# A change to a kernel

A Trainium2 kernel in raw Bass. Each change is traced through the code before it is run; then its result is given, and at the end why.

## The inputs

From the reference program:

~~~python
kernel_name = 'mk_adj_preln_d4_adj_r2_d5c449'
~~~

The reference program's inputs, by name, type and shape:

~~~text
x: float32 [8192, 64]
adj: float32 [8192, 8192]
L0_gnn_u: float32 [8192, 64]
L1_gnn_W: float32 [64, 128]
L2_gnn_t: float32 [1]
L3_gnn_W0: float32 [64, 64]
L3_gnn_b0: float32 [64]
L3_gnn_W1: float32 [64, 64]
L3_gnn_b1: float32 [64]
L3_gnn_W2: float32 [64, 64]
L3_gnn_b2: float32 [64]
~~~

## The kernel

This version passes the check below.

~~~python
from contextlib import ExitStack
import concourse.bass as bass
from concourse import mybir
P = 128
N = 8192
D = 64
TILES = N // P
BT = 8
BLOCK = BT * P
BLOCKS = N // BLOCK
SUMS_POOL = (2, 6)
SUMS_DVE = (0, 3, 5)
ST = 4
CHUNK = 512
PASSES = 6
LINEAR = {2: 0, 4: 1, 5: 2, 6: 3}
NORM = {1: 0, 2: 1, 3: 2}
DIRECT = (3, 7)
SPLIT = [k for k in range(BT) if k not in DIRECT]
KEEP_FROM = 0.1
KEEP_SCALE = 1.0 / 0.9
EPS = 1e-5
TURN_H_AT, PE_AT = 0, 2
STEPS_AT = {1: (5, 6, 7), 2: (3, 4, 5), 3: (5, 6, 7), 4: (3, 4, 5), 5: (3, 4, 5), 6: (3, 4, 5)}
ALU = mybir.AluOpType
ACT = mybir.ActivationFunctionType
AX = mybir.AxisListType.X
F32 = mybir.dt.float32
F32R = mybir.dt.float32r
def bodies_before(s, r):
    if s == 1:
        return BLOCKS * r
    return BLOCKS * BLOCKS + (s - 2) * (BLOCKS * (BLOCKS + 1) // 2) + r * (r + 1) // 2
def squares_before(s, r):
    if s == 3:
        return r * (r - 1) // 2
    return BLOCKS * (BLOCKS - 1) // 2 + (s - 4) * (BLOCKS * (BLOCKS + 1) // 2) + r * (r + 1) // 2
def square_splits_before(s, r):
    return (s - 4) * (BLOCKS * (BLOCKS + 1) // 2) + r * (r + 1) // 2
def paired_before(r):
    return r * (r - 1) // 2
def static(r):
    return isinstance(r, int)
def in_register(eng, value, top=1 << 14):
    if static(value):
        return value
    return eng.snap(eng.to_reg(value), donate=True, min_val=0, max_val=top)
def place(eng, s, r):
    return r if s % 2 else in_register(eng, BLOCKS - 1 - r, BLOCKS - 1)
def row_blocks(eng, row):
    row(0, 0)
    with eng.Fori(0, BLOCKS // 2 - 1) as i:
        row(eng.snap(2 * i + 1), 1)
        row(eng.snap(2 * i + 2), 0)
    row(BLOCKS - 1, 1)
class Body:
    def __init__(self, s, g, b, c, q, rb, jb, j, paired, corner):
        self.s, self.rb, self.jb, self.j, self.paired, self.corner = s, rb, jb, j, paired, corner
        self.loaded = g
        self.squared = b
        self.split = c
        self.summed = q
def bodies(eng, s, r, run):
    g = bodies_before(s, r)
    b = squares_before(s, r) if s >= 3 else 0
    c = square_splits_before(s, r) if s >= 4 else 0
    q = paired_before(r) if s == 1 else 0
    g, b, c, q = [v if static(v) else eng.snap(v) for v in (g, b, c, q)]
    rb = place(eng, s, r)
    run(Body(s, g, b, c, q, rb, rb, r, False, True))
    if s == 1 and not (static(r) and r == BLOCKS - 1):
        with eng.Fori(r + 1, BLOCKS) as j:
            run(Body(s, (BLOCKS - 1) * r + j, 0, 0, q, rb, j, j, False, False))
    if not (static(r) and r == 0):
        with eng.Fori(0, r) as j:
            jb = place(eng, s, j)
            run(Body(s, (BLOCKS - 1) * r + BLOCKS + j if s == 1 else g + 1 + j,
                     b + j if s == 3 else b + 1 + j, c + 1 + j, q + j if s == 1 else 0, rb, jb, j, s < PASSES, False))
def half(s):
    return slice(0, D) if s % 2 else slice(D, 2 * D)
def build(nc, x_d, adj_d, u_d, w2_d, wl_d, eye_d, out_d):
    with ExitStack() as ctx:
        def sb(name, shape, dt=F32):
            return ctx.enter_context(nc.sbuf_tensor(name, shape, dt))
        def sem(name):
            return ctx.enter_context(nc.semaphore(name))
        adj = sb("adj", [P, BT, BLOCK])
        hi = sb("hi", [P, BT, BLOCK], F32R)
        lo = sb("lo", [P, BT, BLOCK], F32R)
        h = sb("h", [P, TILES, 2 * D])
        x = sb("x", [P, TILES, D])
        partial = sb("partial", [P, N])
        stat_two = sb("stat_two", [P, ST, 2, P], F32R)
        stat_one = sb("stat_one", [P, ST, 2, P], F32R)
        stat_raw = sb("stat_raw", [P, ST, P])
        tall = sb("tall", [P, BLOCK])
        lhs = sb("lhs", [P, BLOCK])
        w2 = sb("w2", [P, 2 * D])
        wl = sb("wl", [D + 1, 3, D])
        eye = sb("eye", [P, P])
        ones = sb("ones", [P, P], F32R)
        ones_raw = sb("ones_raw", [P, P])
        sum_pool = sb("sum_pool", [P, BLOCK])
        sum_dve = lhs
        zeros = sb("zeros", [P, P], F32R)
        xc = sb("xc", [P, BT, D])
        xsq = sb("xsq", [P, BT, D])
        degree_inv = sb("degree_inv", [P, TILES])
        rsum, mneg, vsum, var, std, r0, nt, rstd = [
            sb(name, [P, BT]) for name in ("rsum", "mneg", "vsum", "var", "std", "r0", "nt", "rstd")]
        ps = ctx.enter_context(nc.psum_tensor("ps", [P, 8 * CHUNK], F32))
        acc = [ps[:, 0:BLOCK], ps[:, BLOCK:2 * BLOCK]]
        one_acc, two_acc = acc
        degree = ps[:, 2 * BLOCK:3 * BLOCK]
        lin_two = ps[:, 2 * BLOCK:3 * BLOCK]
        lin = ps[:, 2 * BLOCK:2 * BLOCK + CHUNK]
        turned = ps[:, 3 * BLOCK:4 * BLOCK]
        adj_loaded = [sem(f"adj_loaded{k}") for k in range(BT)]
        x_loaded = sem("x_loaded")
        u_loaded = sem("u_loaded")
        weights_loaded = sem("weights_loaded")
        used = sem("used")
        copied = sem("copied")
        split = sem("split")
        squared = sem("squared")
        square_hi = sem("square_hi")
        square_split = sem("square_split")
        staged = sem("staged")
        stage_step = sem("stage_step")
        acc_taken_act = sem("acc_taken_act")
        acc_taken_dve = sem("acc_taken_dve")
        tall_half = sem("tall_half")
        h_copied = sem("h_copied")
        h_turned = sem("h_turned")
        tall_turned = sem("tall_turned")
        lhs_ready = sem("lhs_ready")
        lin_done = sem("lin_done")
        h_ready = sem("h_ready")
        added_pool = sem("added_pool")
        added_dve = sem("added_dve")
        degree_done = sem("degree_done")
        var_ready = sem("var_ready")
        std_ready = sem("std_ready")
        step = sem("step")
        out_ready = sem("out_ready")
        stored = sem("stored")
        def row_done(s, r):
            return BT * bodies_before(s, r + 1) + BT
        def cols(rb):
            return bass.ds(rb * BLOCK, BLOCK)
        def before(s, r):
            if static(r) and r == 0:
                return (s - 1, BLOCKS - 1, 1)
            return (s, r - 1, None)
        block = ctx.enter_context(nc.Block())
        @block.sync
        def _(sp):
            def load(o):
                for k in range(BT):
                    tile = in_register(sp, o.rb * TILES + o.jb * BT + k, BLOCKS * TILES - 1)
                    free = BT * o.loaded + k + 1
                    if o.s <= 2:
                        before = o.summed if o.s == 1 else paired_before(BLOCKS)
                        slots, added = (SUMS_POOL, added_pool) if k in SUMS_POOL else (SUMS_DVE, added_dve)
                        sums = in_register(sp, len(slots) * before + slots.index(k) + 1) if k in slots else None
                        sp.wait_ge(split, free)
                        if k in slots and (o.s == 1 or static(o.j) and o.j == 0 and o.corner):
                            sp.wait_ge(added, sums)
                    elif o.s == 3 or o.s == 4 and static(o.j) and o.j == 0 and o.corner or k in DIRECT:
                        sp.wait_ge(used, free)
                    else:
                        sp.wait_ge(square_split, len(SPLIT) * o.split + SPLIT.index(k) + 1)
                    sp.dma_start(adj[:, k, :], adj_d[tile]).then_inc(adj_loaded[k], 16)
            for s in range(1, PASSES + 1):
                row_blocks(sp, lambda r, parity, s=s: bodies(sp, s, r, load))
        @block.gpsimd
        def _(pool):
            def stage(o):
                s, own = o.s, half(o.s)
                pool.sem_clear(stage_step)
                if s == 1 and not o.paired:
                    if static(o.rb) and o.rb == 0:
                        pool.wait_ge(h_ready, o.j + 1)
                elif o.corner and static(o.j) and o.j == 0:
                    pool.wait_ge(h_ready, BLOCKS * s)
                elif o.paired:
                    pool.wait_ge(h_ready, BLOCKS * s + o.j + 1)
                steps = 0
                for k in range(BT):
                    pool.wait_ge(used, BT * o.loaded + BT - ST + k + 1)
                    tile = h[:, bass.ds(o.jb * BT + k, 1), :].rearrange("p a c -> p (a c)")
                    if s >= 4 and k in DIRECT:
                        nc.gpsimd.tensor_copy(stat_raw[:, k % ST, :] if o.paired else stat_raw[:, k % ST, own],
                                              tile if o.paired else tile[:, own]).then_inc(staged, 1)
                        continue
                    if s == 3:
                        src, a, b = tile[:, own], stat_two[:, k % ST, 0, 0:D], stat_two[:, k % ST, 0, D:2 * D]
                    elif o.paired:
                        src, a, b = tile, stat_two[:, k % ST, 0, :], stat_two[:, k % ST, 1, :]
                    else:
                        src, a, b = tile[:, own], stat_one[:, k % ST, 0, own], stat_one[:, k % ST, 1, own]
                    nc.gpsimd.tensor_copy(a, src).then_inc(stage_step, 1)
                    steps += 1
                    if s == 3 and o.paired:
                        nc.gpsimd.tensor_copy(stat_raw[:, k % ST, :], tile).then_inc(stage_step, 1)
                        steps += 1
                    pool.wait_ge(stage_step, steps)
                    nc.gpsimd.tensor_tensor(b, src, a.bitcast(F32), ALU.subtract).then_inc(staged, 1)
                    if s == 1 and o.paired and k in SUMS_POOL:
                        pool.wait_ge(adj_loaded[k], 16 * o.loaded + 16)
                        pool.wait_ge(acc_taken_dve, o.rb)
                        pool.wait_ge(added_pool, len(SUMS_POOL) * (o.summed + 1) + SUMS_POOL.index(k))
                        nc.gpsimd.tensor_tensor(sum_pool[:, :], sum_pool[:, :], adj[:, k, :],
                                                ALU.add).then_inc(added_pool, 1)
            def fill(half_tiles, value):
                nc.gpsimd.memset(half_tiles.bitcast(F32), value).then_inc(stage_step, 1)
            for s in range(1, PASSES + 1):
                if s in (1, 2, 5, 6):
                    pool.sem_clear(stage_step)
                    other = half(s + 1)
                    if s > 1:
                        pool.wait_ge(used, row_done(s - 1, BLOCKS - 1))
                    fill(stat_one[:, :, 0, other], 1.0 if s == 1 else 0.0)
                    fill(stat_one[:, :, 1, other], 0.0)
                    pool.wait_ge(stage_step, 2)
                row_blocks(pool, lambda r, parity, s=s: bodies(pool, s, r, stage))
            for r in range(BLOCKS):
                rb = place(pool, PASSES, r)
                pool.wait_ge(out_ready, r + 1)
                pool.dma_start(out_d[:, rb * BT:rb * BT + BT, :], x[:, rb * BT:rb * BT + BT, :]).then_inc(stored, 16)
            pool.wait_ge(stored, 16 * BLOCKS)
        @block.tensor
        def _(pe):
            def products(out, st, k, moving, start=False):
                for m in moving:
                    for c in range(0, BLOCK, CHUNK):
                        last = nc.tensor.matmul(out[:, c:c + CHUNK], st, m[:, k, c:c + CHUNK], start=start, stop=False,
                                                skip_group_check=True)
                    start = False
                return last
            def clear(out, whole):
                for c in range(0, BLOCK, P if whole else CHUNK):
                    nc.tensor.matmul(out[:, c:c + P], zeros[:, :], zeros[:, :], start=c % CHUNK == 0, stop=False,
                                     skip_group_check=True)
            def multiply(o, parity, steps):
                s, own = o.s, half(o.s)
                for k in range(BT):
                    pe.wait_ge(staged, BT * o.loaded + k + 1)
                    start = o.corner and k == 0
                    if s <= 3:
                        pe.wait_ge(split, BT * o.loaded + BT + k + 1)
                    elif k in DIRECT:
                        pe.wait_ge(squared, BT * o.squared + k + 1)
                    else:
                        pe.wait_ge(square_split, len(SPLIT) * o.split + len(SPLIT) + SPLIT.index(k) + 1)
                    if s == 3:
                        last = products(one_acc, stat_two[:, k % ST, 0, :], k, (hi, lo), start)
                        if o.paired:
                            pe.wait_ge(squared, BT * o.squared + k + 1)
                            last = products(two_acc, stat_raw[:, k % ST, :], k, (adj,))
                    elif s >= 4 and k in DIRECT:
                        if o.paired:
                            last = products(acc[parity], stat_raw[:, k % ST, :], k, (adj,))
                        else:
                            last = products(acc[parity][own, :], stat_raw[:, k % ST, own], k, (adj,))
                    else:
                        out = acc[parity] if s > 1 else two_acc if o.paired else one_acc
                        st = stat_two if o.paired else stat_one
                        products(out, st[:, k % ST, 0, :], k, (hi, lo), start)
                        last = products(out, st[:, k % ST, 1, :], k, (hi,))
                        if s == 1 and o.paired and k not in SUMS_POOL + SUMS_DVE:
                            last = products(degree, ones[:, :], k, (hi, lo))
                    last.then_inc(used, 1)
                    for do in steps.get(k, ()):
                        do()
            def turn_h(r):
                pe.wait_ge(h_copied, r + 1)
                pe.wait_ge(tall_half, BLOCKS + r)
                for t in range(BT):
                    last = nc.tensor.transpose(turned[:, t * P:(t + 1) * P], lhs[:, t * P:(t + 1) * P], eye[:, :])
                last.then_inc(h_turned, 1)
            def turn_sums(s, r):
                pe.wait_ge(acc_taken_dve, (s - 1) * BLOCKS + r + 1)
                pe.wait_ge(tall_half, (s - 1) * BLOCKS + r + 1)
                for t in range(BT):
                    last = nc.tensor.transpose(turned[:, t * P:(t + 1) * P], tall[:, t * P:(t + 1) * P], eye[:, :])
                last.then_inc(tall_turned, 1)
            def linear(s, r):
                w, to, n = (w2[:, :], lin_two, 2 * D) if s == 2 else (wl[:, LINEAR[s] - 1, :], lin, D)
                src = tall[:, :] if s == 2 else lhs[0:D + 1, :]
                if s > 2:
                    pe.wait_ge(acc_taken_dve, BLOCKS * (s - 1) + r + 1)
                else:
                    pe.wait_ge(lhs_ready, r + 1)
                    pe.wait_ge(tall_half, BLOCKS + r + 1)
                for t in range(BT):
                    last = nc.tensor.matmul(to[:, t * n:(t + 1) * n], src[:, t * P:(t + 1) * P], w, start=True, stop=True)
                last.then_inc(lin_done, 1)
            def steps_behind(s, r):
                if s in (1, 3):
                    return {PE_AT: [lambda: turn_sums(s, r)]}
                if s == 2:
                    return {TURN_H_AT: [lambda: turn_h(r)], PE_AT: [lambda: linear(s, r)]}
                return {PE_AT: [lambda: linear(s, r)]}
            pe.wait_ge(used, BT)
            pe.wait_ge(split, BT)
            pe.wait_ge(weights_loaded, 48)
            for s in range(1, PASSES + 1):
                def row(r, parity, s=s):
                    first = static(r) and r == 0
                    rows = BLOCKS * (s - 1) + r
                    if s > 1 or not first:
                        ago = 0 if s in (1, 3) or first else 1
                        pe.wait_ge(acc_taken_dve, rows - ago)
                        if s not in (2, 3, PASSES) or first and s != 3:
                            pe.wait_ge(acc_taken_act, rows - ago - (BLOCKS if s > 2 else 0))
                        elif s == 3 and not first:
                            pe.wait_ge(acc_taken_act, BLOCKS + r)
                    if s in (1, 3):
                        clear(two_acc, first)
                    if s == 1:
                        clear(degree, first)
                    behind = {} if first else steps_behind(*before(s, r)[:2])
                    bodies(pe, s, r, lambda o: multiply(o, parity, behind if o.corner else {}))
                    if s == 1 and not first:
                        pe.wait_ge(added_pool, len(SUMS_POOL) * (paired_before(r + 1) + 1))
                        pe.wait_ge(added_dve, len(SUMS_DVE) * (paired_before(r + 1) + 1))
                        products(degree, ones_raw[:, :], 0, (sum_pool[:, :].unsqueeze(1),
                                                             sum_dve[:, :].unsqueeze(1))).then_inc(degree_done, 1)
                row_blocks(pe, row)
                for do in [do for _, dos in sorted(steps_behind(s, BLOCKS - 1).items()) for do in dos]:
                    do()
        @block.scalar
        def _(act):
            act.dma_start(x[:, :, :], x_d).then_inc(x_loaded, 16)
            act.dma_start(partial[:, 0:TILES * D].rearrange("p (t d) -> p t d", d=D), u_d).then_inc(u_loaded, 16)
            act.dma_start(w2[:, :], w2_d).then_inc(weights_loaded, 16)
            act.dma_start(wl[:, :, :], wl_d).then_inc(weights_loaded, 16)
            act.dma_start(eye[:, :], eye_d).then_inc(weights_loaded, 16)
            def root(n):
                act.wait_ge(var_ready, n + 1)
                nc.scalar.activation(std[:, :], var[:, :], ACT.Sqrt).then_inc(std_ready, 1)
            def square(o, k):
                nc.scalar.activation(adj[:, k, :], adj[:, k, :], ACT.Square).then_inc(squared, 1)
            def square_behind(o, k):
                act.wait_ge(split, BT * o.loaded + BT + k + 1)
                square(o, k)
            def prepare(o, steps):
                s = o.s
                if s == 1 and static(o.rb) and o.rb == 0:
                    root(o.j)
                for k in range(BT):
                    act.wait_ge(adj_loaded[k], 16 * o.loaded + 16)
                    if s <= 3:
                        act.wait_ge(used, BT * o.loaded + k + 1)
                        nc.scalar.activation(hi[:, k, :], adj[:, k, :], ACT.Copy).then_inc(copied, 1)
                        if s == 3 and o.paired and k >= 1:
                            square_behind(o, k - 1)
                    else:
                        square(o, k)
                    for do in steps.get(k, ()):
                        do()
                if s == 3 and o.paired:
                    square_behind(o, BT - 1)
            def take(s, r, parity):
                rb = place(act, s, r)
                done = in_register(act, row_done(s, r))
                to = partial[half(s + 1), cols(rb)]
                n = (BLOCKS if s == 2 else 2 * BLOCKS) + r
                if s == 2:
                    act.wait_ge(h_turned, r + 1)
                    nc.scalar.activation(tall[D:2 * D, :], turned[D:2 * D, :], ACT.Copy).then_inc(tall_half, 1)
                    return
                act.wait_ge(used, done)
                if s == 1:
                    nc.scalar.activation(tall[:, :], one_acc, ACT.Copy).then_inc(tall_half, 1)
                    nc.scalar.activation(to, two_acc[half(2), :], ACT.Copy).then_inc(acc_taken_act, 1)
                elif s == 3:
                    nc.scalar.activation(tall[D:2 * D, :], one_acc[D:2 * D, :], ACT.Copy).then_inc(tall_half, 1)
                    nc.scalar.activation(to, two_acc[half(4), :], ACT.Copy).then_inc(acc_taken_act, 1)
                elif s < PASSES:
                    nc.scalar.activation(to, acc[parity][half(s + 1), :], ACT.Copy).then_inc(acc_taken_act, 1)
            def copy_h(r):
                rb = place(act, 2, r)
                act.wait_ge(h_ready, 2 * BLOCKS)
                act.wait_ge(tall_half, BLOCKS + r)
                nc.scalar.activation(lhs[:, :].rearrange("p (t c) -> p t c", t=BT), h[:, bass.ds(rb * BT, BT), :],
                                     ACT.Copy).then_inc(h_copied, 1)
            def steps_behind(s, r, parity):
                steps = {}
                if s == 2:
                    steps[TURN_H_AT] = [lambda: copy_h(r)]
                steps.setdefault(STEPS_AT[s][0], []).append(lambda: take(s, r, parity))
                if s in NORM:
                    steps.setdefault(STEPS_AT[s][2], []).append(lambda: root(BLOCKS * (1 + NORM[s]) + r))
                return steps
            for s in range(1, PASSES + 1):
                def row(r, parity, s=s):
                    behind = {}
                    if s > 1 or not (static(r) and r == 0):
                        behind = steps_behind(*before(s, r)[:2], 1 - parity)
                    bodies(act, s, r, lambda o: prepare(o, behind if o.corner else {}))
                row_blocks(act, row)
        @block.vector
        def _(dve):
            count = [0]
            def begin():
                dve.sem_clear(step)
                count[0] = 0
            def link(ins):
                count[0] += 1
                ins.then_inc(step, 1)
                dve.wait_ge(step, count[0])
            def wide(v):
                return v[:, :].unsqueeze(2).broadcast_to([P, BT, D])
            def norm_begin(xb):
                link(nc.vector.tensor_reduce(rsum[:, :], xb, AX, ALU.add))
                link(nc.vector.tensor_scalar(mneg[:, :], rsum[:, :], -1.0 / D, None, ALU.mult))
                link(nc.vector.tensor_tensor(xc[:, :, :], xb, wide(mneg), ALU.add))
                link(nc.vector.tensor_tensor(xsq[:, :, :], xc[:, :, :], xc[:, :, :], ALU.mult))
                link(nc.vector.tensor_reduce(vsum[:, :], xsq[:, :, :], AX, ALU.add))
                nc.vector.tensor_scalar(var[:, :], vsum[:, :], 1.0 / D, EPS, ALU.mult, ALU.add).then_inc(var_ready, 1)
            def norm_end(n, hb, keep=None):
                dve.wait_ge(std_ready, n + 1)
                link(nc.vector.reciprocal(r0[:, :], std[:, :]))
                link(nc.vector.tensor_tensor(nt[:, :], r0[:, :], r0[:, :], ALU.mult))
                link(nc.vector.tensor_tensor(nt[:, :], nt[:, :], var[:, :], ALU.mult))
                link(nc.vector.tensor_scalar(nt[:, :], nt[:, :], -0.5, 1.5, ALU.mult, ALU.add))
                link(nc.vector.tensor_tensor(rstd[:, :], r0[:, :], nt[:, :], ALU.mult))
                if keep is None:
                    nc.vector.scalar_tensor_tensor(hb, xc[:, :, :], 0.0, wide(rstd), ALU.max,
                                                   ALU.mult).then_inc(h_ready, 1)
                    return
                link(nc.vector.scalar_tensor_tensor(xsq[:, :, :], xc[:, :, :], 0.0, wide(rstd), ALU.max, ALU.mult))
                link(nc.vector.tensor_scalar(xc[:, :, :], keep, KEEP_FROM, KEEP_SCALE, ALU.is_ge, ALU.mult))
                nc.vector.tensor_tensor(hb, xsq[:, :, :], xc[:, :, :], ALU.mult).then_inc(h_ready, 1)
            nc.vector.memset(zeros[:, :].bitcast(F32), 0.0).then_inc(used, BT)
            nc.vector.memset(ones[:, :].bitcast(F32), 1.0).then_inc(split, BT)
            nc.vector.memset(ones_raw[:, :], 1.0).then_inc(square_split, len(SPLIT))
            dve.wait_ge(square_split, len(SPLIT))
            dve.sem_inc(added_pool, len(SUMS_POOL))
            dve.sem_inc(added_dve, len(SUMS_DVE))
            dve.sem_inc(degree_done, 1)
            dve.wait_ge(x_loaded, 16)
            dve.wait_ge(u_loaded, 16)
            def prepare(o, steps):
                s = o.s
                if s == 1 and static(o.rb) and o.rb == 0:
                    begin()
                    norm_begin(x[:, bass.ds(o.j * BT, BT), :])
                    norm_end(o.j, h[:, bass.ds(o.j * BT, BT), half(1)],
                             keep=partial[:, bass.ds(o.j * BT * D, BT * D)].rearrange("p (t d) -> p t d", d=D))
                for k in range(BT):
                    if s <= 3:
                        dve.wait_ge(copied, BT * o.loaded + k + 1)
                        nc.vector.tensor_tensor(lo[:, k, :], adj[:, k, :], hi[:, k, :].bitcast(F32),
                                                ALU.subtract).then_inc(split, 1)
                        if s == 1 and o.paired and k in SUMS_DVE:
                            dve.wait_ge(added_dve, len(SUMS_DVE) * (o.summed + 1) + SUMS_DVE.index(k))
                            nc.vector.tensor_tensor(sum_dve[:, :], sum_dve[:, :], adj[:, k, :],
                                                    ALU.add).then_inc(added_dve, 1)
                    elif k in SPLIT:
                        n = len(SPLIT) * o.split + SPLIT.index(k) + 1
                        dve.wait_ge(squared, BT * o.squared + k + 1)
                        dve.wait_ge(used, BT * o.loaded + k + 1)
                        nc.vector.tensor_scalar(hi[:, k, :], adj[:, k, :], 1.0, None, ALU.mult).then_inc(square_hi, 1)
                        dve.wait_ge(square_hi, n)
                        nc.vector.tensor_tensor(lo[:, k, :], adj[:, k, :], hi[:, k, :].bitcast(F32),
                                                ALU.subtract).then_inc(square_split, 1)
                    for do in steps.get(k, ()):
                        do()
            def steps_behind(s, r, parity):
                def names():
                    rb = place(dve, s, r)
                    tiles = bass.ds(rb * BT, BT)
                    return rb, x[:, tiles, :], h[:, tiles, half(s)], h[:, tiles, half(s + 1)]
                def take():
                    rb = place(dve, s, r)
                    own = partial[half(s), cols(rb)]
                    begin()
                    dve.wait_ge(used, row_done(s, r))
                    if s == 1:
                        dve.wait_ge(tall_half, r + 1)
                        dve.wait_ge(degree_done, r + 1)
                        nc.vector.memset(sum_pool[:, :], 0.0)
                        nc.vector.memset(sum_dve[:, :], 0.0)
                        link(nc.vector.tensor_tensor(tall[0:D, :], tall[0:D, :], two_acc[0:D, :], ALU.add))
                        nc.vector.tensor_tensor(tall[D:2 * D, :], tall[D:2 * D, :], degree[D:2 * D, :],
                                                ALU.add).then_inc(acc_taken_dve, 1)
                    elif s == 2:
                        nc.vector.tensor_tensor(tall[0:D, :], acc[parity][half(2), :], own,
                                                ALU.add).then_inc(lhs_ready, 1)
                        nc.vector.tensor_scalar(partial[half(3), cols(rb)], acc[parity][half(3), :], 1.0, None,
                                                ALU.mult).then_inc(acc_taken_dve, 1)
                    elif s == 3:
                        if static(r):
                            dve.wait_ge(h_turned, BLOCKS)
                            link(nc.vector.memset(lhs[D:D + 1, :], 1.0))
                        nc.vector.tensor_tensor(tall[0:D, :], one_acc[0:D, :], own, ALU.add).then_inc(acc_taken_dve, 1)
                    else:
                        nc.vector.tensor_tensor(lhs[0:D, :], acc[parity][half(s), :], own,
                                                ALU.add).then_inc(acc_taken_dve, 1)
                def middle():
                    rb, xb, own, nxt = names()
                    tiles = bass.ds(rb * BT, BT)
                    sums = turned.rearrange("p (t c) -> p t c", t=BT)
                    lint = lin.rearrange("p (t c) -> p t c", t=BT)
                    if s == 1:
                        dve.wait_ge(tall_turned, r + 1)
                        link(nc.vector.tensor_tensor(xb, sums[:, :, 0:D], xb, ALU.add))
                        link(nc.vector.tensor_scalar(degree_inv[:, tiles].unsqueeze(2), sums[:, :, D:D + 1], 1.0, None,
                                                     ALU.max))
                        link(nc.vector.reciprocal(degree_inv[:, tiles], degree_inv[:, tiles]))
                        norm_begin(xb)
                    elif s == 2:
                        dve.wait_ge(lin_done, r + 1)
                        two = lin_two.rearrange("p (t c) -> p t c", t=BT)
                        link(nc.vector.tensor_tensor(xc[:, :, :], two[:, :, 0:D],
                                                     degree_inv[:, tiles].unsqueeze(2).broadcast_to([P, BT, D]), ALU.mult))
                        link(nc.vector.tensor_tensor(xc[:, :, :], two[:, :, D:2 * D], xc[:, :, :], ALU.add))
                        link(nc.vector.scalar_tensor_tensor(xb, xc[:, :, :], 0.0, xb, ALU.max, ALU.add))
                        norm_begin(xb)
                    elif s == 3:
                        dve.wait_ge(tall_turned, BLOCKS + r + 1)
                        link(nc.vector.tensor_reduce(xc[:, :, :], turned.rearrange("p (t a c) -> p t c a", t=BT, a=2),
                                                     AX, ALU.add))
                        link(nc.vector.tensor_tensor(xsq[:, :, :], xc[:, :, :], own, ALU.mult))
                        link(nc.vector.tensor_reduce(rsum[:, :], xsq[:, :, :], AX, ALU.add))
                        link(nc.vector.tensor_scalar(mneg[:, :], rsum[:, :], -0.01, 1.0, ALU.mult, ALU.add))
                        link(nc.vector.scalar_tensor_tensor(xb, own, -0.1, xb, ALU.mult, ALU.add))
                        link(nc.vector.tensor_tensor(xb, xb, wide(mneg), ALU.add))
                        norm_begin(xb)
                    elif s < PASSES:
                        dve.wait_ge(lin_done, LINEAR[s] * BLOCKS + r + 1)
                        nc.vector.tensor_scalar(nxt, lint, 1.0, None, ALU.mult).then_inc(h_ready, 1)
                    else:
                        dve.wait_ge(lin_done, LINEAR[s] * BLOCKS + r + 1)
                        nc.vector.tensor_tensor(xb, lint, xb, ALU.add).then_inc(out_ready, 1)
                def end():
                    rb, xb, own, nxt = names()
                    norm_end(BLOCKS * (1 + NORM[s]) + r, nxt)
                steps = {}
                for at, do in zip(STEPS_AT[s], (take, middle, end) if s in NORM else (take, middle)):
                    steps.setdefault(at, []).append(do)
                return steps
            for s in range(1, PASSES + 1):
                def row(r, parity, s=s):
                    behind = {}
                    if s > 1 or not (static(r) and r == 0):
                        behind = steps_behind(*before(s, r)[:2], 1 - parity)
                    bodies(dve, s, r, lambda o: prepare(o, behind if o.corner else {}))
                row_blocks(dve, row)
            for _, dos in sorted(steps_behind(PASSES, BLOCKS - 1, 1).items()):
                for do in dos:
                    do()
def kernel(x, adj, L0_gnn_u, L1_gnn_W, L2_gnn_t, L3_gnn_W0, L3_gnn_b0, L3_gnn_W1, L3_gnn_b1, L3_gnn_W2, L3_gnn_b2):
    import numpy as np
    import concourse.bacc as bacc
    from concourse.bass_utils import run_bass_kernel_spmd
    def rows_on_partitions(a):
        return np.ascontiguousarray(np.asarray(a).reshape(TILES, P, D).transpose(1, 0, 2))
    weights = [(L3_gnn_W0, L3_gnn_b0), (L3_gnn_W1, L3_gnn_b1), (L3_gnn_W2, L3_gnn_b2)]
    w2 = np.zeros((2 * D, 2 * D), np.float32)
    w2[0:D, 0:D] = np.asarray(L1_gnn_W)[:, D:].T
    w2[D:, D:] = np.asarray(L1_gnn_W)[:, 0:D].T
    arrays = {
        "x_in": rows_on_partitions(x),
        "adj_in": np.ascontiguousarray(np.asarray(adj).reshape(BLOCKS, BLOCK, TILES, P).transpose(0, 2, 3, 1)).reshape(
            BLOCKS * TILES, P, BLOCK),
        "u_in": rows_on_partitions(L0_gnn_u),
        "w2_in": w2,
        "wl_in": np.ascontiguousarray(np.stack([np.concatenate([np.asarray(w).T, np.asarray(b)[None, :]], axis=0)
                                                for w, b in weights], axis=1)),
        "eye_in": np.eye(P, dtype=np.float32),
    }
    nc = bacc.Bacc("TRN2", target_bir_lowering=False, num_devices=1)
    aps = [nc.dram_tensor(name, a.shape, mybir.dt.from_np(a.dtype), kind="ExternalInput").ap()
           for name, a in arrays.items()]
    out = nc.dram_tensor("out", (P, TILES, D), F32, kind="ExternalOutput").ap()
    build(nc, *aps, out)
    r = run_bass_kernel_spmd(nc, [arrays], core_ids=[0])
    return np.ascontiguousarray(r.results[0]["out"].transpose(1, 0, 2)).reshape(N, D)
~~~

## The check

Each version is built for the chip and then run in the instruction-level simulator with its race detector on. The run must end, and the outputs must be finite and agree with the reference within bounds. A version can fail by a data race, a semaphore race, a deadlock, NaN or inf, wrong values, a read of memory that it has not written, or a refusal by the build. The simulator fills memory that was never written with NaN and refuses most reads of bytes that still belong to an earlier tile.

## Change 1, to the kernel above

~~~diff
--- before.py
+++ after.py
@@ -20,7 +20,7 @@
 KEEP_FROM = 0.1
 KEEP_SCALE = 1.0 / 0.9
 EPS = 1e-5
-TURN_H_AT, PE_AT = 0, 2
+TURN_H_AT, PE_AT = 0, 0
 STEPS_AT = {1: (5, 6, 7), 2: (3, 4, 5), 3: (5, 6, 7), 4: (3, 4, 5), 5: (3, 4, 5), 6: (3, 4, 5)}
 ALU = mybir.AluOpType
 ACT = mybir.ActivationFunctionType
~~~

### Trace

1. The diff has one hunk: `TURN_H_AT, PE_AT = 0, 2` becomes `0, 0`. `PE_AT` is read only in the tensor block's `steps_behind`. It moves `turn_sums` (passes 1 and 3; `turned`, banks 6-7; `tall_turned`) and `linear` (passes 2, 4, 5, 6; `lin`/`lin_two`, banks 4-5; `lin_done`) from after k=2 to after k=0 of the next row's corner body. `TURN_H_AT` keeps the value 0 and is used by PE and by ACT.

2. Pass 1 first. Could `turn_sums(1, r)` after k=0 block on work that needs PE at k=1 or k=2? It waits for `acc_taken_dve >= r + 1` and `tall_half >= r + 1`. At the start of row r+1, `ago = 0`, so PE has already waited for `acc_taken_dve >= r + 1`. The DVE `take` that gives it comes after its own wait `tall_half >= r + 1`. Both waits are therefore already met at k=0.

3. Does that row-start wait itself resolve, with r=0 and row 1 having g = 8? DVE `take` sits after k=5 and needs `copied` up to 8*8+6 = 70. ACT's copy of k needs `used >= 64 + k + 1`. Row 0 ends with `used` = 8 + 64 = 72 = `row_done(1, 0)`, enough for all eight k. `degree_done >= 1` is met by the initial `sem_inc`. The row proceeds.

4. Does the earlier transpose race on `turned` or `tall`? The reader of `turned` for row r-1 is DVE `middle` at k=6 of row r. `acc_taken_dve` for row r is raised by DVE in row r+1, after that read was waited on through `link`. The next write of `tall` by ACT waits for `used >= row_done`, raised by matmuls that PE issues after these transposes; PE matmuls start and complete in program order by the Trainium skill's TensorE page. Pass 1 is ordered.

5. At the end of pass 1, the loop over `steps_behind(1, 7).items()` runs `turn_sums(1, 7)` before pass 2. It does not depend on the key's value. Row 0 of pass 2 has `behind = {}` on PE.

6. Pass 2, `steps_behind(2, r)` on PE is the literal `{TURN_H_AT: [lambda: turn_h(r)], PE_AT: [lambda: linear(s, r)]}`. With both names equal to 0 the keys coincide. A Python dict literal with a repeated key keeps the last value, so the result is `{0: [linear]}`. The `turn_h` entry is gone. Is it called from anywhere else? The tail loop after the pass uses the same dict, so it also holds only `linear(2, 7)`. No call to `turn_h` remains.

7. Which waits depended on it? `last.then_inc(h_turned, 1)` is in `turn_h` alone, so `h_turned` stays 0. ACT's `take` for s == 2 has `act.wait_ge(h_turned, r + 1)`, and pass 3's DVE `take` has `dve.wait_ge(h_turned, BLOCKS)`.

8. Trip through pass 2, row 1, with steps behind of row 0. ACT at k=0 runs `copy_h(0)`: `h_ready >= 16` is reached from eight initial norms plus the eight `end` steps of pass 1, the last at k=7 in pass 2 row 0; `tall_half >= 8` holds. At k=3 ACT enters `take(2, 0)` and waits for `h_turned >= 1`, which never comes. Thus `tall_half` stays at 8.

9. PE after k=0 runs `linear(2, 0)`. `lhs_ready >= 1` can be raised by DVE's `take` at k=3, since it needs only `used >= row_done(2, 0)`. Then `pe.wait_ge(tall_half, BLOCKS + r + 1)` asks for 9. ACT raises it only past its blocked wait. PE stops there, DVE stops at `lin_done >= 1` or on `copied`, and Pool and SP run out of `used` and `split`.

10. Could a race be met before this? ACT's write of `lhs` in `copy_h` follows `h_ready >= 16`, after DVE's last memset of `sum_dve` and its `link` chain. DVE's write of `tall[0:D]` in pass 2 waits for `used` past row 0, behind `turn_sums(1, 7)` on PE. Neither is opened by the move. No operand or shape changes, so no hardware rule on operands or shapes is newly engaged.

11. Weighing: pass 1 should run correctly, and pass 2 row 1 should stop on every schedule, because the colliding dict keys drop `turn_h` and leave `h_turned` without an incrementer. The forecast is a hang with ACT on `h_turned >= 1` and PE on `tall_half >= 9`.

Verdict before the run: it deadlocks (chance of passing: 2 in 100).

### Result

The version deadlocked.

~~~text
DeadlockException: Deadlock detected!
simulate(): machine quiescent with 39 timeline(s) still parked — deadlock:
  core 0 I-14012: parked on SemWait { wait: SyncWait { sync_type: semaphore, id: 123, ant_name: Some("h_turned"), wait_mode: sem_ge_reg, wait_value: None, wait_reg: Some("Activation_tmp_13952") }, receive_overhead_ns: 8 }
  core 0 I-16296: parked on SemWait { wait: SyncWait { sync_type: semaphore, id: 112, ant_name: Some("copied"), wait_mode: sem_ge_reg, wait_value: None, wait_reg: Some("DVE_tmp_16293") }, receive_overhead_ns: 7 }
  core 0 I-19095: parked on SemWait { wait: SyncWait { sync_type: semaphore, id: 113, ant_name: Some("split"), wait_mode: sem_ge_reg, wait_value: None, wait_reg: Some("SP_tmp_1142") }, receive_overhead_ns: 0 }
  core 0 I-19568: parked on SemWait { wait: SyncWait { sync_type: semaphore, id: 111, ant_name: Some("used"), wait_mode: sem_ge_reg, wait_value: None, wait_reg: Some("Pool_tmp_4937") }, receive_overhead_ns: 8 }
  core 0 I-9762: parked on SemWait { wait: SyncWait { sync_type: semaphore, id: 121, ant_name: Some("tall_half"), wait_mode: sem_ge_reg, wait_value: None, wait_reg: Some("PE_tmp_9759") }, receive_overhead_ns: 29 }
[cut]
~~~

## Trying a fix

Step 6 found it: with `PE_AT` equal to `TURN_H_AT`, the pass 2 dict keeps only `linear`. The message agrees: `Activation_tmp_13952` belongs to ACT's `h_turned` wait and `PE_tmp_9759` to PE's `tall_half` wait. Both calls are needed, `turn_h` first; the other engines' dicts already append.

~~~diff
--- before.py
+++ after.py
@@ -301,5 +301,7 @@
                     return {PE_AT: [lambda: turn_sums(s, r)]}
                 if s == 2:
-                    return {TURN_H_AT: [lambda: turn_h(r)], PE_AT: [lambda: linear(s, r)]}
+                    steps = {TURN_H_AT: [lambda: turn_h(r)]}
+                    steps.setdefault(PE_AT, []).append(lambda: linear(s, r))
+                    return steps
                 return {PE_AT: [lambda: linear(s, r)]}
             pe.wait_ge(used, BT)
~~~

Key 0 now holds `turn_h` and then `linear`, so `h_turned` rises and ACT can raise `tall_half`. The new risk is PE blocking after k=0 until ACT and DVE finish `take` at k=3. Up to there they need only `used` counts of the previous body, so no cycle appears. The same holds for `linear` in passes 4 to 6, and the buffers keep their waits. Chance of passing: 93 in 100.

The patched version passed the check.

The run confirms that both calls can sit behind k=0, `turn_h` first, and that every pass then ends; the patched version was not run on a chip. It cures the fault and keeps both constants at 0, giving up no part of the change. The tail loop reads the same dictionary and is mended with it. One clause of the forecast is false: "they need only `used` counts of the previous body". ACT's `take(2, r)` also needs `h_turned`, which PE's `turn_h` raises just before `linear`.

## Why change 1 failed

The deciding rule is Python's: a dict literal with a repeated key keeps the last value, so the emitted program has no increment of `h_turned`. Before the change, `PE_AT` was 2 and the two keys were distinct. A chip would hang too, since the increment is missing from the program itself; the Trainium skill's page on debugging hangs lists unsatisfiable semaphore waits as a cause.

The trace in hindsight. Step 6 decided it by seeing that the colliding keys drop `turn_h`; steps 7 and 8 followed the missing increment to ACT.

Step 9 left open where DVE stops: "at `lin_done >= 1` or on `copied`". The code settles it. The `lin_done` wait is in `middle`, run after k=4's own work. In that body `loaded` is 64 + 1 = 65, so DVE first needs `copied >= 8*65 + 5 = 525`, while ACT stopped at 524. Only `copied` can hold it, and the message agrees.

The other numbers recount correctly: 70 and 72 in step 3, 16 and 8 in step 8, 9 in step 9. The first result already showed that pass 1 does not block with the earlier `turn_sums`. The patched version passed with it still at k=0, which bears out step 4 on races as well. No second fault appeared.

To carry over. When a change makes two scheduling constants equal, check each table keyed by them: a dict literal silently drops the earlier entry, while `setdefault(...).append` keeps both. Then look for waits on any semaphore that only the dropped step raises.
